# A change to a kernel

A Trainium2 kernel in raw Bass. Each change is traced through the code before it is run; then its result is given, and at the end why.

## The inputs

From the reference program:

~~~python
kernel_name = 'mk_adj_ffn_d2_adj_r2_c61b6f'
~~~

The reference program's inputs, by name, type and shape:

~~~text
x: float32 [128, 64, 128]
adj: float32 [128, 64, 64]
L0_gnn_epsilon: float32 []
L0_gnn_W1: float32 [128, 512]
L0_gnn_b1: float32 [512]
L0_gnn_rms_weight: float32 [512]
L0_gnn_W2: float32 [512, 128]
L0_gnn_b2: float32 [128]
L0_ffn_W1: float32 [128, 512]
L0_ffn_b1: float32 [512]
L0_ffn_Wg: float32 [512, 8]
L0_ffn_bg: float32 [8]
L0_ffn_Wd: float32 [8, 512, 128]
L0_ffn_bd: float32 [8, 128]
L1_gnn_W: float32 [128, 128]
L1_gnn_b: float32 [128]
L1_ffn_Wr: float32 [128, 8]
L1_ffn_br: float32 [8]
L1_ffn_W1: float32 [8, 128, 256]
L1_ffn_b1: float32 [8, 256]
L1_ffn_W2: float32 [8, 256, 128]
L1_ffn_b2: float32 [8, 128]
L1_ffn_gamma: float32 [128]
L1_ffn_beta: float32 [128]
~~~

## The kernel

This version passes the check below. Parts that the changes do not touch are left out, as marked.

~~~python
from contextlib import ExitStack
import concourse.bass as bass
from concourse import mybir
F32 = mybir.dt.float32
F16 = mybir.dt.float16
I32 = mybir.dt.int32
U32 = mybir.dt.uint32
ALU = mybir.AluOpType
ACT = mybir.ActivationFunctionType
AX = mybir.AxisListType
P = 128
GRAPHS, NODES, D = 128, 64, 128
HID = 512
EXPERTS = 8
FF = 256
TOKENS = GRAPHS * NODES
TILES = TOKENS // P
PER = 4
GROUPS = TILES // PER
WIDE = PER * P
CH = HID // P
# ... lines 22 to 28 stand in the diff
RMS_EPS = 1e-6
CAPACITY = float(-(-TOKENS * 5 // (4 * EXPERTS)))
BATCHES = (TILES + EXPERTS + PER - 1) // PER
# ... lines 32 to 34 left out
REGION = EXPERTS * STRIDE + (BLOCKS - TILES) * P
class Group:
    LIMIT = GROUPS
    def __init__(self, i, off):
        self.i, self.off = i, off
        self.parity = off % 2
        self.half = i + off // 2
        self.n = i * 2 + off
    def plus(self, k):
        return type(self)(self.i, self.off + k)
    def live(self):
        return not isinstance(self.n, int) or 0 <= self.n < self.LIMIT
    def tile(self, t):
        return self.n * PER + t
# ... lines 49 to 52 left out
def reached(eng, sem, count):
    if not isinstance(count, int) or count > 0:
        eng.wait_ge(sem, count)
def over_groups(eng, body, lead, tail, kind=Group, ahead=1):
    pairs = (kind.LIMIT - lead - ahead) // 2
    for n in range(lead):
        body(kind(0, n))
    with eng.Fori(0, pairs) as i:
        body(kind(i, lead))
        body(kind(i, lead + 1))
    for n in range(lead + 2 * pairs, kind.LIMIT + tail):
        body(kind(0, n))
def build(nc, x_in, adj_in, eps_in, gw1_in, gb1_in, rms_in, gw2_in, gb2_in, fw1_in, fb1_in, wg_in,
# ... lines 66 to 72 left out
    class Carve:
        def __init__(self, tensor):
            self.tensor, self.at = tensor, 0
        def take(self, *shape, dt=F32):
            n = 1
            for s in shape:
                n *= s
            words = n if dt == F32 else n // 2
            v = self.tensor[:, self.at:self.at + words]
            self.at += words
            if dt == F16:
                v = v.bitcast(F16)
            if len(shape) == 2:
                v = v.rearrange("p (a b) -> p a b", b=shape[1])
            if len(shape) == 3:
                v = v.rearrange("p (a b c) -> p a b c", b=shape[1], c=shape[2])
            return v
    with ctx:
        X = sb("X", [P, TILES, D])
        XN3 = sb("XN3", [P, TILES, D])
        ROWS_IN = nc.dram_tensor("rows_in", (REGION, D), F32)
# ... lines 94 to 98 left out
        FW1 = [sb(f"FW1{s}", [P, HID], F16) for s in "HL"]
        NWT = [sb(f"NWT{s}", [P, D], F16) for s in "HL"]
        PIECE = 512
        L1_PIECE = EXPERTS
        PIECES = L1_PIECE + EXPERTS
        WEXP = sb("WEXP", [P, PIECES, 2 * PIECE + D], F16)
        W1_AT, W2_AT = (0, PIECE), (FF, PIECE + FF)
# ... lines 106 to 112 stand in the diff
            n_rows += n
        BROW = sb("BROW", [2, n_rows], F16)
        ROWS_A = row_at["nb"]
        ROWSCALE = sb("ROWSCALE", [2, 1])
        def brow(k, a, n):
            return BROW[0:2, row_at[k] + a:row_at[k] + a + n]
        IDENT = sb("IDENT", [P, P])
# ... lines 120 to 122 left out
        ONES16 = sb("ONES16", [P, P], F16)
        BEFORE16 = sb("BEFORE16", [P, P], F16)
# ... lines 125 to 128 left out
        POS = sb("POS", [P, TILES], U32)
# ... lines 130 to 132 left out
        RIOTA = sb("RIOTA", [P, EXPERTS])
# ... lines 134 to 137 left out
        FB1 = sb("FB1", [P, CH])
        FB1R = sb("FB1R", [CH, P])
        BGB = sb("BGB", [P, EXPERTS])
# ... lines 141 to 152 left out
        WORK = sb("WORK", [P, WORK_WORDS])
        PS = ctx.enter_context(nc.psum_tensor("PS", [P, 8, 512], F32))
# ... lines 155 to 157 left out
        S_GW2 = near.take(CH, D)
        late = Carve(SLOT3[:])
        S_FW1 = late.take(HID)
# ... lines 161 to 171 stand in the diff
        A_GH = [a2.take(WIDE, dt=F16) for _ in range(2)]
        A_GL = [a2.take(WIDE, dt=F16) for _ in range(2)]
        A_SS = [a2.take(1) for _ in range(2)]
# ... lines 175 to 179 left out
        A_RSTD = [a2.take(PER) for _ in range(2)]
        hidden_at = a2.at
        A_H = [a2.take(HID) for _ in range(4)]
# ... lines 183 to 217 stand in the diff
        PROB_SUM = b.take(TILES, 1)
        s_x = Carve(XN3[:, :, :].rearrange("p a b -> p (a b)"))
# ... lines 220 to 223 left out
        S_HL = [s_x.take(CH, WIDE, dt=F16) for _ in range(2)]
        assert s_x.at <= TILES * D
# ... lines 226 to 232 stand in the diff
        C_Y = [c.take(PER, D) for _ in range(2)]
        C_XN = c.take(PER, D)
# ... lines 235 to 252 left out
        D_NB = d.take(PER)
# ... lines 254 to 265 left out
        w_near, w_late = sem("weights_near"), sem("weights_late")
# ... lines 267 to 269 left out
        prep_hi, prep_done, transposed = sem("weights_hi_ready"), sem("weights_ready"), sem("weights_transposed")
        piece_scaled, piece_lo = sem("piece_scaled"), sem("piece_lo_ready")
        load = [sem("load_even"), sem("load_odd")]
        store = [sem("store_even"), sem("store_odd")]
        A = {k: sem("A_" + k) for k in (
            "mv", "veps", "rstd", "xn", "xn_hi", "xn_lo",
            "offd", "deg", "dis",
            "adjT", "adj_hi", "adj_lo",
            "agg", "agg_hi", "agg_lo",
            "h", "sq", "seps", "rs", "norm",
            "silu", "hT", "hT_hi", "hT_lo",
            "y", "x1")}
        B = {k: sem("B_" + k) for k in (
            "mv", "veps", "rstd", "nb", "xn", "xT", "xT_hi", "xT_lo",
            "h", "gelu", "logits", "lg", "step", "onehot", "rank", "pos")}
        zeroed, scattered, cleared = sem("B_zeroed"), sem("B_scattered"), sem("B_cleared")
        T = {k: sem("T_" + k) for k in ("ends", "tails", "step", "numbers", "rows", "table", "places", "z", "exp", "prob")}
        S = {k: sem("S_" + k) for k in (
            "xT", "xT_hi", "xT_lo", "h", "gelu", "h_hi", "h_lo", "y", "out")}
# ... lines 289 to 319 left out
        def _(sp):
# ... lines 321 to 335 left out
            def late_weights():
                sp.wait_ge(buffers_clear, 3)
                for dst, src in ((S_FW1, fw1_in), (S_WG, wg_in.rearrange("(c p) e -> p c e", p=P)), (S_NW, nw_in),
                                 (FB1R[:], fb1_in.rearrange("(c p) -> c p", p=P)), (BGB[:], bg_in.partition_broadcast(P)),
                                 (BR[:], br_in.partition_broadcast(P)), (GAMMA[:], gamma_in.partition_broadcast(P)),
                                 (BETA[:], beta_in.partition_broadcast(P)), (WR[:], wr_in),
# ... lines 342 to 350 stand in the diff
            def l1_expert_weights():
                sp.dma_start(S_EXP[:, L1_PIECE:, 0:FF], ew1_in.rearrange("e d f -> d e f")).then_inc(w_experts_l1, 16)
# ... lines 353 to 356 left out
            sp.wait_ge(zeroed, 1)
# ... lines 358 to 374 left out
            def s_load(q):
                rows = block_numbers(q, 1, REGION // P - 1)
# ... lines 377 to 414 left out
        def _(pool):
# ... lines 416 to 447 left out
            def ln_power(g, k, sems):
                power(NORM[k]["rs"], NORM[k]["ve"], sems["veps"], g.n + 1, sems["rstd"], PER)
            def a_rstd(g):
                power(A_RSTD[g.parity], A_VE[g.parity], A["veps"], g.n + 1, A["rstd"], PER)
            def a_offd(g):
                pool.wait_ge(load[g.parity], g.half * 48 + 48)
                reached(pool, A["deg"], g.n)
                nc.gpsimd.tensor_tensor(A_OFF, A_ADJ[g.parity], NOTI[:, :].unsqueeze(1).broadcast_to([P, PER, P]), ALU.mult).then_inc(A["offd"], 1)
            def a_xlo(g):
                j = g.parity
                pool.wait_ge(A["xn_hi"], g.n + 1)
                pool.wait_ge(A["xn"], g.n + 1)
                reached(pool, A["agg"], g.n - 1)
                nc.gpsimd.tensor_tensor(A_XL[j], A_XN[j], A_XH[j], ALU.subtract).then_inc(A["xn_lo"], 1)
# ... lines 462 to 467 stand in the diff
                        n = g.tile(t)
                        power(A_RS[t % 2], A_SE[t % 2], A["seps"], n + 1, A["rs"], 1)
# ... lines 470 to 483 stand in the diff
                                        ALU.subtract).then_inc(piece_lo, 1)
            a_offd(Group(0, 0))
            a_rstd(Group(0, 0))
# ... lines 487 to 505 stand in the diff
                    n = g.tile(t)
                    nc.gpsimd.indirect_dma_start(out=C_Y[g.parity][:, t], out_offset=None, in_=ROWS_OUT[:, :],
                                                 in_offset=bass.IndirectOffsetOnAxis(ap=POS[:, n:n + 1], axis=0)).then_inc(gathered[g.parity], 16)
# ... lines 509 to 542 left out
        def _(act):
# ... lines 544 to 558 left out
            def late_rows_hi():
                nc.scalar.activation(M_ROWB, S_ROWB, ACT.Copy, scale=ROWSCALE[:, 0:1]).then_inc(prep_hi, 1)
                nc.scalar.activation(EBIAS[:], S_EB, ACT.Copy, scale=SCALE).then_inc(prep_hi, 1)
# ... lines 562 to 567 left out
            def adj_hi(g):
                act.wait_ge(A["adjT"], g.n + 1)
                nc.scalar.activation(ADJH[:, bass.ds(g.n * PER, PER), :], PS[:, 0, :].rearrange("p (a b) -> p a b", b=P), ACT.Copy).then_inc(A["adj_hi"], 1)
            def xn_hi(g):
                act.wait_ge(A["xn"], g.n + 1)
                reached(act, A["agg"], g.n - 1)
                nc.scalar.activation(A_XH[g.parity], A_XN[g.parity], ACT.Copy).then_inc(A["xn_hi"], 1)
# ... lines 575 to 581 stand in the diff
                        n = g.tile(t)
                        act.wait_ge(A["h"], n + 1)
                        reached(act, A["rs"], n - 1)
                        reached(act, A["sq"], n - 1)
                        nc.scalar.activation(A_JUNK[t % 2], PS[:, 2 + t % 2, :], ACT.Square, scale=UNSCALE * HID ** -0.5,
                                             accum_out=A_SS[t % 2]).then_inc(A["sq"], 1)
                    if t == 0 and g.plus(1).live():
                        adj_hi(g.plus(1))
                    g1, t1 = behind(g, t, 1)
                    g2, t2 = behind(g, t, 2)
                    if g2.live():
                        n = g2.tile(t2)
                        act.wait_ge(A["hT"], n + 1)
                        reached(act, A["y"], n - 1)
                        nc.scalar.activation(A_HH[t2 % 2], PS[:, 4 + t2 % 2, :].rearrange("p (a b) -> p a b", b=P), ACT.Copy).then_inc(A["hT_hi"], 1)
                    if t == 0 and g.plus(1).live():
                        xn_hi(g.plus(1))
                    if t == 1 and g.plus(-1).live():
                        piece(g.plus(-1))
                    if g1.live():
                        n = g1.tile(t1)
                        act.wait_ge(A["norm"], n + 1)
# ... lines 604 to 652 stand in the diff
                act.wait_ge(S["xT"], q.n + 1)
                reached(act, S["h"], (q.n - 1) * CH)
                nc.scalar.activation(S_XH[q.parity], PS[:, 0, :], ACT.Copy).then_inc(S["xT_hi"], 1)
            def s_gelu(q, c):
                act.wait_ge(S["h"], q.n * CH + c + 1)
                reached(act, S["h_lo"], q.n * CH - CH + c + 1)
                nc.scalar.activation(S_H[:, c], PS[:, 1 + c, :], ACT.Gelu, bias=FB1[:, c:c + 1], scale=UNSCALE).then_inc(S["gelu"], 1)
# ... lines 660 to 710 left out
            def d_norm(g):
# ... lines 712 to 715 left out
                for t in range(PER):
                    last = nc.scalar.activation(D_NORM[g.parity][:, t], PS[:, 4 + g.parity, t * D:(t + 1) * D], ACT.Identity,
                                                bias=D_NB[:, t:t + 1], scale=NORM["D"]["rs"][:, t:t + 1])
# ... lines 719 to 732 left out
        def _(dve):
            def split_rows(dst, staged, masked):
                return nc.vector.scalar_tensor_tensor(dst, staged, SCALE, masked, ALU.mult, ALU.subtract)
            def near_lo():
# ... lines 737 to 742 left out
                nc.vector.tensor_tensor(EPSL[:], EPSI, EPSH[:], ALU.subtract).then_inc(prep_done, 1)
                dve.wait_ge(prep_hi, 1)
                split_rows(BROW[:, 0:ROWS_A], S_ROWA, M_ROWA)
                for n, (dst, src) in enumerate(((GW1, S_GW1), (GW2, S_GW2))):
                    dve.wait_ge(prep_hi, n + 2)
                    nc.vector.scalar_tensor_tensor(dst[1][:], src, SCALE, dst[0][:], ALU.mult, ALU.subtract).then_inc(prep_done, 1)
            def late_lo():
# ... lines 750 to 766 stand in the diff
                dve.drain()
                for t in range(PER):
                    last = nc.vector.bn_aggr(mv[:, t], st[:, t])
                last.then_inc(s_mv, 1)
                dve.wait_ge(s_mv, at)
                nc.vector.tensor_scalar(ve, mv[:, :, 1], LN_EPS, None, ALU.add).then_inc(s_ve, 1)
# ... lines 773 to 778 left out
            def ln_stats(g, k, sems):
                statistics(x_tile(g), NORM[k]["st"], NORM[k]["mv"], NORM[k]["ve"], sems["mv"], sems["veps"], g.n + 1)
            def ln_shift(k, at, sems):
                dve.wait_ge(sems["rstd"], at)
                nc.vector.scalar_tensor_tensor(NORM[k]["nb"], NORM[k]["mv"][:, :, 0], -1.0, NORM[k]["rs"], ALU.mult, ALU.mult).then_inc(sems["nb"], 1)
            def a_stats(g):
                dve.wait_ge(load[g.parity], g.half * 48 + 48)
                statistics(x_tile(g), A_STATS[g.parity], A_MV[g.parity], A_VE[g.parity], A["mv"], A["veps"], g.n + 1)
# ... lines 787 to 791 left out
                normalise(lambda t: A_XN[j][:, t], x_tile(g), A_MV[j], A_RSTD[j], A["xn"])
            def a_deg(g):
                dve.wait_ge(A["offd"], g.n + 1)
                nc.vector.tensor_reduce(DEG[:, bass.ds(g.n * PER, PER)], A_OFF, AX.X, ALU.add).then_inc(A["deg"], 1)
            def a_adjlo(g):
                dve.wait_ge(A["adj_hi"], g.n + 1)
                s = bass.ds(g.n * PER, PER)
                nc.vector.tensor_tensor(ADJL[:, s, :], PS[:, 0, :].rearrange("p (a b) -> p a b", b=P), ADJH[:, s, :], ALU.subtract).then_inc(A["adj_lo"], 1)
# ... lines 800 to 806 stand in the diff
                    g1, t1 = behind(g, t, 1)
# ... lines 808 to 813 stand in the diff
                        reached(dve, A["hT"], n - 3)
                        nc.vector.scalar_tensor_tensor(A_H[t1], PS[:, 2 + t1 % 2, :], A_RS[t1 % 2][:, 0:1], RMSW[:],
                                                       ALU.mult, ALU.mult).then_inc(A["norm"], 1)
                    if t == 2 and g.plus(2).live():
                        a_stats(g.plus(2))
                    if g.live():
                        dve.wait_ge(A["sq"], g.tile(t) + 1)
                        nc.vector.tensor_scalar(A_SE[t % 2], A_SS[t % 2], RMS_EPS, None, ALU.add).then_inc(A["seps"], 1)
                    if t == 3 and up.live():
                        a_agglo(up)
                    if t == 1 and up.live():
                        a_adjlo(up)
                    if g2.live():
                        n = g2.tile(t2)
                        dve.wait_ge(A["hT_hi"], n + 1)
                        reached(dve, A["y"], n - 1)
# ... lines 830 to 849 stand in the diff
            dve.wait_ge(const_done, 1)
            nc.vector.tensor_scalar(HALVES[:, 0:1], LANE[:], float(NODES), None, ALU.is_lt)
            nc.vector.tensor_scalar(HALVES[:, 1:2], LANE[:], float(NODES), None, ALU.is_ge)
            nc.vector.tensor_scalar(ROWSCALE[:], IDENT[0:2, 1:2], SCALE, None, ALU.mult).then_inc(row_scale, 1)
            a_adjlo(g0)
            a_xn(g0)
            a_deg(g0)
# ... lines 857 to 921 stand in the diff
                ins.then_inc(T["step"], 1)
                dve.wait_ge(T["step"], step[0])
# ... lines 924 to 964 left out
                nc.vector.tensor_tensor(S_XL[q.parity], PS[:, 0, :], S_XH[q.parity], ALU.subtract).then_inc(S["xT_lo"], 1)
# ... lines 966 to 1001 left out
                nc.vector.tensor_tensor(C_XL, PS[:, 0, :], C_XH, ALU.subtract).then_inc(C["xT_lo"], 1)
# ... lines 1003 to 1023 left out
                nc.vector.tensor_tensor(ADJL[:, s, :], PS[:, 1, :].rearrange("p (a b) -> p a b", b=P), ADJH[:, s, :], ALU.subtract).then_inc(E["xT_lo"], 1)
# ... lines 1025 to 1117 left out
                nc.vector.scalar_tensor_tensor(D_NB, NORM["D"]["mv"][:, :, 0], -1.0, NORM["D"]["rs"], ALU.mult, ALU.mult).then_inc(DD["nb"], 1)
# ... lines 1119 to 1121 left out
            def d_body(g):
                for t in range(PER):
                    g2, t2 = behind(g, t, 2)
                    a2, ta2 = behind(g, t, -2)
# ... lines 1126 to 1141 left out
        def _(pe):
            pe.wait_ge(const_done, 1)
            def product(dst, lhs, rhs, start=True, stop=True):
                nc.tensor.matmul(dst, lhs[0], rhs[0], start=start, stop=False)
                nc.tensor.matmul(dst, lhs[0], rhs[1], start=False, stop=False)
# ... lines 1147 to 1153 stand in the diff
            def a_aggregate(g):
# ... lines 1155 to 1163 stand in the diff
                    product(dst, lhs, adj, stop=False)
                    last = product(dst, lhs, (EPSH[:], EPSL[:]), start=False)
# ... lines 1166 to 1187 stand in the diff
                        nc.tensor.matmul(dst, ONE2[:], brow("gb1", 0, HID), start=True, stop=False)
                        product(dst, (A_GH[g.parity][:, s], A_GL[g.parity][:, s]), (GW1[0][:], GW1[1][:]), start=False).then_inc(A["h"], 1)
                    if t == 0 and up.live():
                        a_transpose(up)
                    if g2.live():
                        n = g2.tile(t2)
                        pe.wait_ge(A["silu"], n + 1)
                        reached(pe, A["hT_lo"], n - 1)
                        for c in range(CH):
                            last = nc.tensor.transpose(PS[:, 4 + t2 % 2, c * P:(c + 1) * P], A_H[t2][:, c * P:(c + 1) * P], IDENT[:])
                        last.then_inc(A["hT"], 1)
                    if g3.live():
# ... lines 1200 to 1267 stand in the diff
            nc.tensor.matmul(PS[:, 6, 0:2 * P], ONES[:], T_DIAG.rearrange("p a b -> p (a b)"), start=True, stop=True).then_inc(T["rows"], 1)
            def s_transpose(q):
# ... lines 1270 to 1289 left out
            def s_body(q):
                up = q.plus(1)
# ... lines 1292 to 1318 left out
                    nc.tensor.matmul(dst, ONE2[:], brow("nb", 0, D), start=True, stop=False)
# ... lines 1320 to 1349 left out
            nc.tensor.matmul(PS[:, 0, 0:EXPERTS], MEANT[:], WR[:], start=True, stop=True).then_inc(R["logits"], 1)
# ... lines 1351 to 1355 left out
            nc.tensor.matmul(PS[:, 2, 0:TOPK * P], ONES[:], R_DIAG[:, 0:TOPK].rearrange("p a b -> p (a b)"), start=True, stop=True).then_inc(R["rows"], 1)
            pe.wait_ge(R["diagonal"], 2)
            nc.tensor.matmul(PS[:, 5, 0:TOPK * P], ONES[:], R_DIAG[:, TOPK:].rearrange("p a b -> p (a b)"), start=True, stop=True).then_inc(R["rows"], 1)
# ... lines 1359 to 1426 left out
~~~

## The check

Each version is built for the chip and then run in the instruction-level simulator with its race detector on. The run must end, and the outputs must be finite and agree with the reference within bounds. A version can fail by a data race, a semaphore race, a deadlock, NaN or inf, wrong values, a read of memory that it has not written, or a refusal by the build. The simulator fills memory that was never written with NaN and refuses most reads of bytes that still belong to an earlier tile.

## Change 1, to the kernel above

~~~diff
--- before.py
+++ after.py
@@ -22,7 +22,8 @@
 FCH = FF // P
 TOPK = 2
 LO_ROW = 32
-WORK_WORDS = 11520
+WORK_WORDS = 12032
+LAG = 5
 SCALE = 64.0
 UNSCALE = 1.0 / SCALE
 LN_EPS = 1e-5
@@ -106,7 +107,7 @@
         assert PIECES == GROUPS and PIECE == 2 * FF == WIDE
         EBIAS = sb("EBIAS", [P, FF + D], F16)
         CHOSEN = sb("CHOSEN", [P, TILES, 2 * TOPK], F16)
-        ROWS = dict(gb1=HID, gb2=D, nb=D, bd=EXPERTS * D)
+        ROWS = dict(gb1=HID, gb2=D, nb=D)
         row_at, n_rows = {}, 0
         for k, n in ROWS.items():
             row_at[k] = n_rows
@@ -161,11 +162,30 @@
         S_WG = late.take(CH, EXPERTS)
         S_NW = late.take(D)
         S_EB = late.take(FF + D)
+        b = Carve(WORK[:, :])
+        NORM = {"B": dict(st=b.take(PER, 6), mv=b.take(PER, 2), ve=b.take(PER), rs=b.take(PER), nb=b.take(PER))}
+        B_XH = b.take(WIDE, dt=F16)
+        B_XL = b.take(WIDE, dt=F16)
+        rows_at = b.at
+        B_H = b.take(CH, WIDE)
+        LOGITS = b.take(TILES, EXPERTS)
+        LOGIT_MAX = b.take(PER, 1)
+        FIRST = b.take(PER, 1)
+        MARK = b.take(PER, EXPERTS)
+        PLACE = b.take(PER, EXPERTS)
+        ONEHOT = [b.take(PER + 1, EXPERTS, dt=F16) for _ in range(2)]
+        PLACES = b.take(TILES)
+        ZERO = b.take(D)
+        AFTER_B = b.at
+        late_rows = Carve(WORK[:, rows_at:])
+        n_late = D + EXPERTS * D
+        S_ROWB = late_rows.take(n_late)[0:2, :]
+        M_ROWB = late_rows.take(n_late, dt=F16)[0:2, :]
         WORK_A = WORK_WORDS - 3 * WIDE
         a = Carve(WORK[:, WORK_A:])
         A_ADJ = [a.take(PER, P) for _ in range(2)]
         A_OFF = a.take(PER, P)
-        a2 = Carve(WORK[:, 0:WORK_A])
+        a2 = Carve(WORK[:, AFTER_B:WORK_A])
         A_XN = [a2.take(PER, D) for _ in range(2)]
         A_XH = [a2.take(PER, D, dt=F16) for _ in range(2)]
         A_XL = [a2.take(PER, D, dt=F16) for _ in range(2)]
@@ -183,35 +203,21 @@
         A_HH = [a2.take(CH, P, dt=F16) for _ in range(2)]
         A_HL = [a2.take(CH, P, dt=F16) for _ in range(2)]
         A_JUNK = [a2.take(HID, dt=F16) for _ in range(2)]
-        rows = Carve(WORK[:, hidden_at:])
+        rows = Carve(WORK[:, AFTER_B + hidden_at:])
         S_ROWA = rows.take(ROWS_A)[0:2, :]
         M_ROWA = rows.take(ROWS_A, dt=F16)[0:2, :]
         EPSI = rows.take(P)
-        S_ROWB = a2.take(n_rows - ROWS_A)[0:2, :]
-        M_ROWB = a2.take(n_rows - ROWS_A, dt=F16)[0:2, :]
-        assert a2.at <= WORK_A
-        b = Carve(WORK[:, :])
-        NORM = {"B": dict(st=b.take(PER, 6), mv=b.take(PER, 2), ve=b.take(PER), rs=b.take(PER), nb=b.take(PER))}
-        B_XH = b.take(WIDE, dt=F16)
-        B_XL = b.take(WIDE, dt=F16)
-        B_H = b.take(CH, WIDE)
-        LOGITS = b.take(TILES, EXPERTS)
-        LOGIT_MAX = b.take(PER, 1)
-        FIRST = b.take(PER, 1)
-        MARK = b.take(PER, EXPERTS)
-        PLACE = b.take(PER, EXPERTS)
-        ONEHOT = [b.take(PER + 1, EXPERTS, dt=F16) for _ in range(2)]
+        assert AFTER_B + a2.at <= WORK_A
+        b = Carve(WORK[:, AFTER_B:])
         T_COUNT, T_BLOCKS, T_MASK = b.take(EXPERTS), b.take(EXPERTS), b.take(EXPERTS)
         T_FULL = b.take(EXPERTS, ROWS_OF)
         T_SUM = [b.take(2 * EXPERTS) for _ in range(2)]
         T_NUMBERS = b.take(2)
         T_BEFORE = b.take(1)
         T_DIAG = b.take(2, P)
-        PLACES = b.take(TILES)
         T_MOVE = b.take(EXPERTS)
         T_OVER = b.take(TILES, EXPERTS)
         T_PLACE = b.take(TILES)
-        ZERO = b.take(D)
         PROB_MAX = b.take(TILES, 1)
         PROB_Z = b.take(TILES, EXPERTS)
         PROB_E = b.take(TILES, EXPERTS)
@@ -226,7 +232,7 @@
         S_XH = [b.take(WIDE, dt=F16) for _ in range(2)]
         S_XL = [b.take(WIDE, dt=F16) for _ in range(2)]
         S_W = [b.take(2 * PIECE + D, dt=F16) for _ in range(PER)]
-        assert b.at <= WORK_WORDS
+        assert AFTER_B + b.at <= WORK_WORDS
         c = Carve(WORK[:, :])
         for k in ("C", "E"):
             NORM[k] = dict(st=c.take(PER, 6), mv=c.take(PER, 2), ve=c.take(PER), rs=c.take(PER), nb=c.take(PER))
@@ -342,9 +348,8 @@
                                  (S_EB[0:EXPERTS, 0:FF], eb1_in), (S_EB[0:EXPERTS, FF:FF + D], eb2_in),
                                  (S_EB[LO_ROW:LO_ROW + EXPERTS, 0:FF], eb1_in), (S_EB[LO_ROW:LO_ROW + EXPERTS, FF:FF + D], eb2_in)):
                     sp.dma_start(dst, src).then_inc(w_late, 16)
-                for name, src in (("nb", nb_in), ("bd", bd_in.rearrange("e d -> (e d)"))):
-                    at = row_at[name] - ROWS_A
-                    sp.dma_start(S_ROWB[:, at:at + ROWS[name]], src.partition_broadcast(2)).then_inc(w_late, 16)
+                for at, n, src in ((0, D, nb_in), (D, EXPERTS * D, bd_in.rearrange("e d -> (e d)"))):
+                    sp.dma_start(S_ROWB[:, at:at + n], src.partition_broadcast(2)).then_inc(w_late, 16)
                 for c in range(CH):
                     sp.dma_start(S_EXP[:, 0:EXPERTS, c * D:(c + 1) * D],
                                  wd_in.rearrange("e (c p) d -> c p e d", p=P)[c]).then_inc(w_experts_l0, 16)
@@ -462,6 +467,11 @@
             def a_deg(g):
                 pool.wait_ge(A["deg"], g.n + 1)
                 nc.gpsimd.tensor_tensor(DIS[:, bass.ds(g.n * PER, PER)], DEG[:, bass.ds(g.n * PER, PER)], NEGH[:, 0:PER], ALU.pow).then_inc(A["dis"], 1)
+            def b_scatter(g, t):
+                pool.wait_ge(B["pos"], g.n + 1)
+                n = g.tile(t)
+                nc.gpsimd.indirect_dma_start(out=ROWS_IN[:, :], out_offset=bass.IndirectOffsetOnAxis(ap=POS[:, n:n + 1], axis=0),
+                                             in_=XN3[:, n, :], in_offset=None).then_inc(scattered, 16)
             def a_body(g):
                 for t in range(PER):
                     if g.live():
@@ -470,14 +480,16 @@
                     if t == 0 and g.plus(1).live():
                         a_xlo(g.plus(1))
                         a_offd(g.plus(1))
+                    if t == 1 and g.plus(-2).live():
+                        ln_power(g.plus(-2), "B", B)
                     if t == 2 and g.plus(2).live():
                         a_rstd(g.plus(2))
                     if t == 3 and g.plus(1).live():
                         a_deg(g.plus(1))
-                    if isinstance(g.n, int) and g.n == GROUPS and t == 0:
-                        ln_power(Group(0, 0), "B", B)
                     if t == 1 and g.plus(-1).live():
                         piece_lo_part(g.plus(-1))
+                    if g.plus(-LAG).live():
+                        b_scatter(g.plus(-LAG), t)
             def piece_lo_part(g):
                 pool.wait_ge(piece_scaled, g.n + 1)
                 nc.gpsimd.tensor_tensor(WEXP[:, bass.ds(g.n, 1), PIECE:2 * PIECE], S_EXP[:, bass.ds(g.n, 1), :], WEXP[:, bass.ds(g.n, 1), 0:PIECE],
@@ -487,19 +499,8 @@
             a_xlo(Group(0, 0))
             a_deg(Group(0, 0))
             a_rstd(Group(0, 1))
-            over_groups(pool, a_body, 2, 1)
-            def b_scatter(g):
-                pool.wait_ge(B["pos"], g.n + 1)
-                for t in range(PER):
-                    n = g.tile(t)
-                    nc.gpsimd.indirect_dma_start(out=ROWS_IN[:, :], out_offset=bass.IndirectOffsetOnAxis(ap=POS[:, n:n + 1], axis=0),
-                                                 in_=XN3[:, n, :], in_offset=None).then_inc(scattered, 16)
-            for n in range(1, 3):
-                ln_power(Group(0, n), "B", B)
-            for n in range(GROUPS):
-                if n + 3 < GROUPS:
-                    ln_power(Group(0, n + 3), "B", B)
-                b_scatter(Group(0, n))
+            for n in range(GROUPS + LAG):
+                a_body(Group(0, n))
             def c_gather(g):
                 reached(pool, C["x2"], g.n - 1)
                 for t in range(PER):
@@ -575,7 +576,25 @@
             def agg_hi(g):
                 act.wait_ge(A["agg"], g.n + 1)
                 reached(act, A["h"], g.tile(-4))
-                nc.scalar.activation(A_GH[g.parity], PS[:, 1, :], ACT.Copy).then_inc(A["agg_hi"], 1)
+                nc.scalar.activation(A_GH[g.parity], PS[:, 0, :], ACT.Copy).then_inc(A["agg_hi"], 1)
+            def ln_normalise(dst, src, k, at, sems):
+                act.wait_ge(sems["nb"], at)
+                for t in range(PER):
+                    last = nc.scalar.activation(dst(t), src(t), ACT.Identity, bias=NORM[k]["nb"][:, t:t + 1], scale=NORM[k]["rs"][:, t:t + 1])
+                last.then_inc(sems["xn"], 1)
+            def tile_of(tensor, g):
+                return lambda t: tensor[:, bass.ds(g.n * PER + t, 1), :].rearrange("p a b -> p (a b)")
+            def b_norm(g):
+                act.wait_ge(piece_lo, g.n + 1)
+                ln_normalise(tile_of(XN3, g), tile_of(X, g), "B", g.n + 1, B)
+            def b_x_hi(g):
+                act.wait_ge(B["xT"], g.n + 1)
+                reached(act, B["h"], g.n * CH)
+                nc.scalar.activation(B_XH, PS[:, 7, :], ACT.Copy).then_inc(B["xT_hi"], 1)
+            def b_gelu(g, c):
+                act.wait_ge(B["h"], g.n * CH + c + 1)
+                reached(act, B["logits"], g.n)
+                nc.scalar.activation(B_H[:, c], PS[:, 1, :], ACT.Gelu, bias=FB1[:, c:c + 1], scale=UNSCALE).then_inc(B["gelu"], 1)
             def a_body(g):
                 for t in range(PER):
                     if g.live():
@@ -604,49 +623,24 @@
                         nc.scalar.activation(A_H[t1], A_H[t1], ACT.Silu).then_inc(A["silu"], 1)
                     if t == 2 and g.plus(1).live():
                         agg_hi(g.plus(1))
-                if isinstance(g.n, int) and g.n == GROUPS - 1:
+                    if t == 2 and g.plus(-2).live():
+                        b_norm(g.plus(-2))
+                    if t == 0 and g.plus(-4).live():
+                        b_gelu(g.plus(-4), CH - 1)
+                    if t > 0 and g.plus(-3).live():
+                        b_gelu(g.plus(-3), t - 1)
+                    if t == 0 and g.plus(-3).live():
+                        b_x_hi(g.plus(-3))
+                if g.n == 1:
                     late_hi()
+                    late_rows_hi()
+                    act.wait_ge(prep_done, 4)
             adj_hi(Group(0, 0))
             xn_hi(Group(0, 0))
             near_hi()
             agg_hi(Group(0, 0))
-            over_groups(act, a_body, 2, 1)
-            def ln_normalise(dst, src, k, at, sems):
-                act.wait_ge(sems["nb"], at)
-                for t in range(PER):
-                    last = nc.scalar.activation(dst(t), src(t), ACT.Identity, bias=NORM[k]["nb"][:, t:t + 1], scale=NORM[k]["rs"][:, t:t + 1])
-                last.then_inc(sems["xn"], 1)
-            def tile_of(tensor, g):
-                return lambda t: tensor[:, bass.ds(g.n * PER + t, 1), :].rearrange("p a b -> p (a b)")
-            def b_norm(g):
-                ln_normalise(tile_of(XN3, g), tile_of(X, g), "B", g.n + 1, B)
-            def b_x_hi(g):
-                act.wait_ge(B["xT"], g.n + 1)
-                reached(act, B["h"], g.n * CH)
-                nc.scalar.activation(B_XH, PS[:, 4, :], ACT.Copy).then_inc(B["xT_hi"], 1)
-            def b_gelu(g, c):
-                act.wait_ge(B["h"], g.n * CH + c + 1)
-                reached(act, B["logits"], g.n)
-                nc.scalar.activation(B_H[:, c], PS[:, 5 + c % 2, :], ACT.Gelu, bias=FB1[:, c:c + 1], scale=UNSCALE).then_inc(B["gelu"], 1)
-            def b_body(g):
-                if g.plus(1).live():
-                    for c in range(CH):
-                        b_gelu(g.plus(1), c)
-                if g.plus(2).live():
-                    b_x_hi(g.plus(2))
-                if g.plus(3).live():
-                    b_norm(g.plus(3))
-            act.wait_ge(piece_lo, PIECES)
-            b_norm(Group(0, 0))
-            late_rows_hi()
-            b_norm(Group(0, 1))
-            b_x_hi(Group(0, 0))
-            b_norm(Group(0, 2))
-            act.wait_ge(prep_done, 4)
-            for c in range(CH):
-                b_gelu(Group(0, 0), c)
-            b_x_hi(Group(0, 1))
-            over_groups(act, b_body, 2, 0, ahead=3)
+            for n in range(GROUPS + LAG):
+                a_body(Group(0, n))
             act.wait_ge(T["z"], 1)
             nc.scalar.activation(PROB_E, PROB_Z, ACT.Exp).then_inc(T["exp"], 1)
             def s_x_hi(q):
@@ -750,17 +744,18 @@
                 dve.wait_ge(prep_hi, 4)
                 nc.vector.scalar_tensor_tensor(FW1[1][:], S_FW1, SCALE, FW1[0][:], ALU.mult, ALU.subtract)
                 dve.wait_ge(transposed, 1)
-                nc.vector.tensor_copy(FB1[:], PS[:, 0, D:D + CH]).then_inc(prep_done, 1)
+                nc.vector.tensor_copy(FB1[:], PS[:, 7, D:D + CH]).then_inc(prep_done, 1)
             def late_rows_lo():
                 dve.wait_ge(prep_hi, 5)
-                split_rows(BROW[:, ROWS_A:], S_ROWB, M_ROWB)
+                split_rows(BROW[:, ROWS_A:], S_ROWB[:, 0:D], M_ROWB[:, 0:D])
+                split_rows(WEXP[0:2, 0:EXPERTS, 2 * PIECE:], S_ROWB[:, D:].rearrange("p (e d) -> p e d", d=D),
+                           M_ROWB[:, D:].rearrange("p (e d) -> p e d", d=D))
                 dve.wait_ge(prep_hi, 6)
                 rows = slice(LO_ROW, LO_ROW + EXPERTS)
                 nc.vector.scalar_tensor_tensor(EBIAS[rows, :], S_EB[rows, :], SCALE, EBIAS[rows, :], ALU.mult, ALU.subtract)
-                nc.vector.tensor_scalar(NWT[0][:], PS[:, 0, 0:D], SCALE, None, ALU.mult)
+                nc.vector.tensor_scalar(NWT[0][:], PS[:, 7, 0:D], SCALE, None, ALU.mult)
                 dve.drain()
-                nc.vector.tensor_copy(WEXP[0:2, 0:EXPERTS, 2 * PIECE:], brow("bd", 0, EXPERTS * D).rearrange("p (e d) -> p e d", d=D))
-                nc.vector.scalar_tensor_tensor(NWT[1][:], PS[:, 0, 0:D], SCALE, NWT[0][:], ALU.mult, ALU.subtract).then_inc(prep_done, 1)
+                nc.vector.scalar_tensor_tensor(NWT[1][:], PS[:, 7, 0:D], SCALE, NWT[0][:], ALU.mult, ALU.subtract).then_inc(prep_done, 1)
             def statistics(tiles, st, mv, ve, s_mv, s_ve, at):
                 for t in range(PER):
                     nc.vector.bn_stats(st[:, t], tiles(t))
@@ -800,7 +795,44 @@
             def a_agglo(g):
                 dve.wait_ge(A["agg_hi"], g.n + 1)
                 reached(dve, A["h"], g.tile(-4))
-                nc.vector.tensor_tensor(A_GL[g.parity], PS[:, 1, :], A_GH[g.parity], ALU.subtract).then_inc(A["agg_lo"], 1)
+                nc.vector.tensor_tensor(A_GL[g.parity], PS[:, 0, :], A_GH[g.parity], ALU.subtract).then_inc(A["agg_lo"], 1)
+            def b_stats(g):
+                dve.wait_ge(A["x1"], g.n + 1)
+                reached(dve, B["xn"], g.n)
+                ln_stats(g, "B", B)
+            def b_xlo(g):
+                dve.wait_ge(B["xT_hi"], g.n + 1)
+                reached(dve, B["h"], g.n * CH)
+                nc.vector.tensor_tensor(B_XL, PS[:, 7, :], B_XH, ALU.subtract).then_inc(B["xT_lo"], 1)
+            wide = [P, PER, EXPERTS]
+            STEPS = 6
+            def b_step(g, k, ins):
+                ins.then_inc(B["step"], 1)
+                dve.wait_ge(prep_done, 4)
+                dve.wait_ge(B["step"], g.n * STEPS + k)
+            def b_pick(g):
+                lg = LOGITS[:, bass.ds(g.n * PER, PER), :]
+                oh = ONEHOT[g.parity]
+                dve.wait_ge(B["logits"], g.n + 1)
+                nc.vector.tensor_tensor(lg, PS[:, 7, 0:PER * EXPERTS].rearrange("p (a b) -> p a b", b=EXPERTS),
+                                        BGB[:, :].unsqueeze(1).broadcast_to(wide), ALU.add).then_inc(B["lg"], 1)
+                dve.wait_ge(prep_done, 4)
+                dve.wait_ge(B["lg"], g.n + 1)
+                b_step(g, 1, nc.vector.tensor_reduce(LOGIT_MAX[:, :, 0], lg, AX.X, ALU.max))
+                b_step(g, 2, nc.vector.tensor_tensor(MARK, lg, LOGIT_MAX.broadcast_to(wide), ALU.is_ge))
+                b_step(g, 3, nc.vector.tensor_tensor(MARK, MARK, RIOTA[:, :].unsqueeze(1).broadcast_to(wide), ALU.mult))
+                b_step(g, 4, nc.vector.tensor_reduce(FIRST[:, :, 0], MARK, AX.X, ALU.max))
+                nc.vector.tensor_tensor(oh[:, 1:], MARK, FIRST.broadcast_to(wide), ALU.is_equal).then_inc(B["onehot"], 1)
+                dve.wait_ge(B["onehot"], g.n + 2)
+                reached(dve, B["rank"], g.n)
+                with nc.allow_low_precision("whole numbers up to 512"):
+                    nc.vector.tensor_reduce(ONEHOT[1 - g.parity][:, 0], oh.rearrange("p t e -> p e t"), AX.X, ALU.add)
+            def b_place(g):
+                dve.wait_ge(B["rank"], g.n + 1)
+                b_step(g, 5, nc.vector.tensor_tensor(PLACE, ONEHOT[g.parity][:, 1:], PS[:, 7, 0:PER * EXPERTS].rearrange("p (a b) -> p a b", b=EXPERTS), ALU.mult))
+                at = bass.ds(g.n * PER, PER)
+                b_step(g, 6, nc.vector.tensor_reduce(PLACES[:, at], PLACE, AX.X, ALU.add))
+                nc.vector.tensor_copy(POS[:, at], PLACES[:, at]).then_inc(B["pos"], 1)
             def a_body(g):
                 up = g.plus(1)
                 for t in range(PER):
@@ -808,6 +840,8 @@
                     g2, t2 = behind(g, t, 2)
                     if t == 0 and up.live():
                         a_xn(up)
+                    if t == 3 and g.plus(-1).live():
+                        a_out(g.plus(-1))
                     if g1.live():
                         n = g1.tile(t1)
                         dve.wait_ge(A["rs"], n + 1)
@@ -830,20 +864,23 @@
                         nc.vector.tensor_tensor(A_HL[t2 % 2], PS[:, 4 + t2 % 2, :].rearrange("p (a b) -> p a b", b=P), A_HH[t2 % 2], ALU.subtract).then_inc(A["hT_lo"], 1)
                     if t == 1 and up.live():
                         a_deg(up)
-                    if t == 3 and g.plus(-1).live():
-                        a_out(g.plus(-1))
-                    if isinstance(g.n, int) and g.n == GROUPS and t == 0:
-                        dve.wait_ge(A["agg"], GROUPS)
-                        dve.wait_ge(A["x1"], 1)
-                        ln_stats(g0, "B", B)
-                    if isinstance(g.n, int) and g.n == GROUPS and t == 2:
-                        ln_shift("B", 1, B)
-                if isinstance(g.n, int) and g.n == GROUPS - 1:
+                    if t == 0 and g.plus(-2).live():
+                        b_stats(g.plus(-2))
+                    if t == 0 and g.plus(-3).live():
+                        b_xlo(g.plus(-3))
+                    if t == 1 and g.plus(-4).live():
+                        b_pick(g.plus(-4))
+                    if t == 2 and g.plus(-2).live():
+                        ln_shift("B", g.n - 1, B)
+                    if t == 3 and g.plus(-4).live():
+                        b_place(g.plus(-4))
+                if g.n == 1:
                     late_lo()
+                    late_rows_lo()
             def a_out(g):
                 dve.wait_ge(A["y"], g.tile(PER))
                 s = bass.ds(g.n * PER, PER)
-                nc.vector.scalar_tensor_tensor(X[:, s, :], PS[:, 6 + g.parity, :].rearrange("p (a b) -> p a b", b=D), UNSCALE, X[:, s, :],
+                nc.vector.scalar_tensor_tensor(X[:, s, :], PS[:, 6, :].rearrange("p (a b) -> p a b", b=D), UNSCALE, X[:, s, :],
                                                ALU.mult, ALU.add).then_inc(A["x1"], 1)
             g0 = Group(0, 0)
             a_stats(g0)
@@ -857,65 +894,10 @@
             near_lo()
             a_stats(g0.plus(1))
             a_agglo(g0)
-            over_groups(dve, a_body, 2, 1)
-            def b_stats(g):
-                dve.wait_ge(A["x1"], GROUPS)
-                reached(dve, B["xn"], g.n)
-                ln_stats(g, "B", B)
-            def b_xlo(g):
-                dve.wait_ge(B["xT_hi"], g.n + 1)
-                reached(dve, B["h"], g.n * CH)
-                nc.vector.tensor_tensor(B_XL, PS[:, 4, :], B_XH, ALU.subtract).then_inc(B["xT_lo"], 1)
-            wide = [P, PER, EXPERTS]
-            STEPS = 6
-            def b_step(g, k, ins):
-                ins.then_inc(B["step"], 1)
-                dve.wait_ge(prep_done, 4)
-                dve.wait_ge(B["step"], g.n * STEPS + k)
-            def b_pick(g):
-                lg = LOGITS[:, bass.ds(g.n * PER, PER), :]
-                oh = ONEHOT[g.parity]
-                dve.wait_ge(B["logits"], g.n + 1)
-                nc.vector.tensor_tensor(lg, PS[:, 1, 0:PER * EXPERTS].rearrange("p (a b) -> p a b", b=EXPERTS),
-                                        BGB[:, :].unsqueeze(1).broadcast_to(wide), ALU.add).then_inc(B["lg"], 1)
-                dve.wait_ge(prep_done, 4)
-                dve.wait_ge(B["lg"], g.n + 1)
-                b_step(g, 1, nc.vector.tensor_reduce(LOGIT_MAX[:, :, 0], lg, AX.X, ALU.max))
-                b_step(g, 2, nc.vector.tensor_tensor(MARK, lg, LOGIT_MAX.broadcast_to(wide), ALU.is_ge))
-                b_step(g, 3, nc.vector.tensor_tensor(MARK, MARK, RIOTA[:, :].unsqueeze(1).broadcast_to(wide), ALU.mult))
-                b_step(g, 4, nc.vector.tensor_reduce(FIRST[:, :, 0], MARK, AX.X, ALU.max))
-                nc.vector.tensor_tensor(oh[:, 1:], MARK, FIRST.broadcast_to(wide), ALU.is_equal).then_inc(B["onehot"], 1)
-                dve.wait_ge(B["onehot"], g.n + 2)
-                reached(dve, B["rank"], g.n)
-                with nc.allow_low_precision("whole numbers up to 512"):
-                    nc.vector.tensor_reduce(ONEHOT[1 - g.parity][:, 0], oh.rearrange("p t e -> p e t"), AX.X, ALU.add)
-            def b_place(g):
-                dve.wait_ge(B["rank"], g.n + 1)
-                b_step(g, 5, nc.vector.tensor_tensor(PLACE, ONEHOT[g.parity][:, 1:], PS[:, 7, 0:PER * EXPERTS].rearrange("p (a b) -> p a b", b=EXPERTS), ALU.mult))
-                at = bass.ds(g.n * PER, PER)
-                b_step(g, 6, nc.vector.tensor_reduce(PLACES[:, at], PLACE, AX.X, ALU.add))
-                nc.vector.tensor_copy(POS[:, at], PLACES[:, at]).then_inc(B["pos"], 1)
-            def b_body(g):
-                if g.live():
-                    b_pick(g)
-                if g.plus(2).live():
-                    b_xlo(g.plus(2))
-                if g.plus(3).live():
-                    b_stats(g.plus(3))
-                if g.live():
-                    b_place(g)
-                if g.plus(3).live():
-                    ln_shift("B", g.n + 4, B)
             nc.vector.memset(ZERO, 0.0).then_inc(zeroed, 1)
             nc.vector.tensor_scalar(ONEHOT[0][:, 0], EXPERT_ROW[:], 1.0 / P, None, ALU.mult).then_inc(B["onehot"], 1)
-            b_stats(g0.plus(1))
-            ln_shift("B", 2, B)
-            b_xlo(g0)
-            b_stats(g0.plus(2))
-            ln_shift("B", 3, B)
-            late_rows_lo()
-            b_xlo(g0.plus(1))
-            over_groups(dve, b_body, 2, 0, ahead=3)
+            for n in range(GROUPS + LAG):
+                a_body(Group(0, n))
             step = [0]
             def table(ins):
                 step[0] += 1
@@ -1147,7 +1129,7 @@
                 return nc.tensor.matmul(dst, lhs[1], rhs[0], start=False, stop=stop)
             def a_transpose(g):
                 pe.wait_ge(load[g.parity], g.half * 48 + 48)
-                reached(pe, A["adj_lo"], g.n)
+                reached(pe, A["agg_lo"], g.n)
                 for t in range(PER):
                     last = nc.tensor.transpose(PS[:, 0, t * P:(t + 1) * P], A_ADJ[g.parity][:, t], IDENT[:])
                 last.then_inc(A["adjT"], 1)
@@ -1155,9 +1137,8 @@
                 j = g.parity
                 pe.wait_ge(A["adj_lo"], g.n + 1)
                 pe.wait_ge(A["xn_lo"], g.n + 1)
-                reached(pe, A["agg_lo"], g.n)
-                for t in range(PER):
-                    dst = PS[:, 1, t * P:(t + 1) * P]
+                for t in range(PER):
+                    dst = PS[:, 0, t * P:(t + 1) * P]
                     lhs = (A_XH[j][:, t], A_XL[j][:, t])
                     at = bass.ds(g.n * PER + t, 1)
                     adj = (ADJH[:, at, :].rearrange("p a b -> p (a b)"), ADJL[:, at, :].rearrange("p a b -> p (a b)"))
@@ -1166,22 +1147,56 @@
                 last.then_inc(A["agg"], 1)
             def late_transposes():
                 pe.wait_ge(w_late, LATE)
-                pe.wait_ge(A["adj_lo"], GROUPS)
-                nc.tensor.transpose(PS[:, 0, 0:D], S_NW, IDENT[:])
-                nc.tensor.transpose(PS[:, 0, D:D + CH], FB1R[:], IDENT[0:CH, 0:CH]).then_inc(transposed, 1)
+                nc.tensor.transpose(PS[:, 7, 0:D], S_NW, IDENT[:])
+                nc.tensor.transpose(PS[:, 7, D:D + CH], FB1R[:], IDENT[0:CH, 0:CH]).then_inc(transposed, 1)
+            def four_transposes(bank, src, out_sem):
+                for t in range(PER):
+                    last = nc.tensor.transpose(PS[:, bank, t * P:(t + 1) * P], src(t), IDENT[:])
+                last.then_inc(out_sem, 1)
+            def b_transpose(g):
+                pe.wait_ge(B["xn"], g.n + 1)
+                reached(pe, B["pos"], g.n - 1)
+                four_transposes(7, lambda t: XN3[:, bass.ds(g.n * PER + t, 1), :].rearrange("p a b -> p (a b)"), B["xT"])
+            def b_hidden(g, c):
+                pe.wait_ge(B["xT_lo"], g.n + 1)
+                reached(pe, B["gelu"], g.n * CH + c)
+                s = slice(c * P, (c + 1) * P)
+                product(PS[:, 1, :], (FW1[0][:, s], FW1[1][:, s]), (B_XH, B_XL)).then_inc(B["h"], 1)
+            def b_logits(g):
+                pe.wait_ge(B["gelu"], g.n * CH + CH)
+                if g.plus(1).live():
+                    pe.wait_ge(B["xT_lo"], g.n + 2)
+                for t in range(PER):
+                    s = slice(t * P, (t + 1) * P)
+                    for c in range(CH):
+                        last = nc.tensor.matmul(PS[:, 7, t * EXPERTS:(t + 1) * EXPERTS], B_H[:, c, s], S_WG[:, c],
+                                                start=(c == 0), stop=(c == CH - 1))
+                last.then_inc(B["logits"], 1)
+            def b_rank(g):
+                pe.wait_ge(B["onehot"], g.n + 2)
+                oh = ONEHOT[g.parity]
+                nc.tensor.matmul(PS[:, 7, 0:PER * EXPERTS], BEFORE16[:], oh[:, 1:].rearrange("p t e -> p (t e)"), start=True, stop=False)
+                for t in range(PER):
+                    last = nc.tensor.matmul(PS[:, 7, t * EXPERTS:PER * EXPERTS], ONES16[:], oh[:, t:t + 1].broadcast_to([P, PER - t, EXPERTS]),
+                                            start=False, stop=(t == PER - 1))
+                last.then_inc(B["rank"], 1)
             def a_body(g):
                 up = g.plus(1)
                 for t in range(PER):
                     g2, t2 = behind(g, t, 2)
                     g3, t3 = behind(g, t, 3)
+                    if t == 0 and g.plus(-4).live():
+                        b_hidden(g.plus(-4), CH - 1)
+                    if t == 1 and g.plus(-4).live():
+                        b_logits(g.plus(-4))
+                    if t > 0 and g.plus(-3).live():
+                        b_hidden(g.plus(-3), t - 1)
                     if t == 2 and up.live():
                         a_aggregate(up)
                     if g.live():
                         n = g.tile(t)
                         if t == 0:
                             pe.wait_ge(A["agg_lo"], g.n + 1)
-                            if isinstance(g.n, int) and g.n == GROUPS - 1:
-                                late_transposes()
                         reached(pe, A["norm"], n - 1)
                         dst = PS[:, 2 + t % 2, :]
                         s = slice(t * P, (t + 1) * P)
@@ -1200,68 +1215,26 @@
                         n = g3.tile(t3)
                         pe.wait_ge(A["hT_lo"], n + 1)
                         if t3 == 0:
-                            reached(pe, A["x1"], g3.n - 1)
-                        dst = PS[:, 6 + g3.parity, t3 * D:(t3 + 1) * D]
+                            reached(pe, A["x1"], g3.n)
+                        dst = PS[:, 6, t3 * D:(t3 + 1) * D]
                         nc.tensor.matmul(dst, ONE2[:], brow("gb2", 0, D), start=True, stop=False)
                         for c in range(CH):
                             last = product(dst, (A_HH[t3 % 2][:, c], A_HL[t3 % 2][:, c]), (GW2[0][:, c], GW2[1][:, c]), start=False, stop=(c == CH - 1))
                         last.then_inc(A["y"], 1)
+                    if t == 2 and g.plus(-4).live():
+                        b_rank(g.plus(-4))
+                    if t == 3 and g.plus(-2).live():
+                        b_transpose(g.plus(-2))
+                if g.n == 1:
+                    late_transposes()
+                    pe.wait_ge(prep_done, 5)
             g0 = Group(0, 0)
             a_transpose(g0)
             pe.wait_ge(prep_done, 1)
             a_aggregate(g0)
             pe.wait_ge(prep_done, 3)
-            over_groups(pe, a_body, 2, 1)
-            def four_transposes(bank, src, out_sem):
-                for t in range(PER):
-                    last = nc.tensor.transpose(PS[:, bank, t * P:(t + 1) * P], src(t), IDENT[:])
-                last.then_inc(out_sem, 1)
-            def b_transpose(g):
-                pe.wait_ge(B["xn"], g.n + 1)
-                reached(pe, B["xT_lo"], g.n)
-                four_transposes(4, lambda t: XN3[:, bass.ds(g.n * PER + t, 1), :].rearrange("p a b -> p (a b)"), B["xT"])
-            def b_hidden(g, c):
-                pe.wait_ge(B["xT_lo"], g.n + 1)
-                reached(pe, B["gelu"], g.n * CH + c - 1)
-                s = slice(c * P, (c + 1) * P)
-                product(PS[:, 5 + c % 2, :], (FW1[0][:, s], FW1[1][:, s]), (B_XH, B_XL)).then_inc(B["h"], 1)
-            def b_logits(g):
-                pe.wait_ge(B["gelu"], g.n * CH + CH)
-                reached(pe, B["lg"], g.n)
-                for t in range(PER):
-                    s = slice(t * P, (t + 1) * P)
-                    for c in range(CH):
-                        last = nc.tensor.matmul(PS[:, 1, t * EXPERTS:(t + 1) * EXPERTS], B_H[:, c, s], S_WG[:, c],
-                                                start=(c == 0), stop=(c == CH - 1))
-                last.then_inc(B["logits"], 1)
-            def b_rank(g):
-                pe.wait_ge(B["onehot"], g.n + 2)
-                reached(pe, B["pos"], g.n)
-                oh = ONEHOT[g.parity]
-                nc.tensor.matmul(PS[:, 7, 0:PER * EXPERTS], BEFORE16[:], oh[:, 1:].rearrange("p t e -> p (t e)"), start=True, stop=False)
-                for t in range(PER):
-                    last = nc.tensor.matmul(PS[:, 7, t * EXPERTS:PER * EXPERTS], ONES16[:], oh[:, t:t + 1].broadcast_to([P, PER - t, EXPERTS]),
-                                            start=False, stop=(t == PER - 1))
-                last.then_inc(B["rank"], 1)
-            def b_body(g):
-                if g.live():
-                    b_logits(g)
-                if g.plus(1).live():
-                    for c in range(CH):
-                        b_hidden(g.plus(1), c)
-                if g.plus(2).live():
-                    b_transpose(g.plus(2))
-                if g.live():
-                    b_rank(g)
-            pe.wait_ge(A["hT_lo"], TILES)
-            b_transpose(g0)
-            pe.wait_ge(prep_done, 4)
-            pe.wait_ge(A["x1"], GROUPS)
-            for c in range(CH):
-                b_hidden(g0, c)
-            b_transpose(g0.plus(1))
-            for n in range(GROUPS):
-                b_body(Group(0, n))
+            for n in range(GROUPS + LAG):
+                a_body(Group(0, n))
             pe.wait_ge(B["pos"], GROUPS)
             nc.tensor.matmul(PS[:, 7, 0:EXPERTS], ONES16[:], ONEHOT[GROUPS % 2][:, 0], start=True, stop=True).then_inc(T["ends"], 1)
             pe.wait_ge(T["numbers"], 1)
~~~

### Trace

1. Hunks in order.
   - `WORK_WORDS` 12032 and `LAG = 5`.
   - `bd` leaves `ROWS`.
   - The B buffers are carved at the bottom of WORK, and `S_ROWB`/`M_ROWB` alias from `rows_at`. The A buffers are carved from `AFTER_B`, as are the T buffers.
   - sp's two row loads get their offsets written out.
   - Pool: `ln_power`, `b_scatter` per tile and `a_body` are unrolled 21 times.
   - ACT: aggregate moves to bank 0, and `b_norm`, `b_x_hi` (bank 7) and `b_gelu` (bank 1) are interleaved. Late work comes after body 1.
   - DVE: the same interleave, with `a_out` earlier and from bank 6. `bd` is split straight into WEXP.
   - PE: bank 0 serves adjT and agg, bank 1 B hidden, bank 6 y, and bank 7 xT, logits, rank and the late transposes. The `lg` wait in `b_logits` and the `pos ≥ g.n` wait in `b_rank` are gone.

2. Space. NORM takes 44 words, and B_XH plus B_XL take 512, so `rows_at` = 556. B_H ends at 2604, LOGITS at 3116, LOGIT_MAX/FIRST at 3124, MARK/PLACE at 3188, ONEHOT at 3228, PLACES at 3292 and ZERO at 3420, which is AFTER_B.
   The late rows take 1152 + 576 = 1728 words and end at 2284, inside B_H.
   WORK_A = 12032 − 1536 = 10496, so the A area has 7076 words. Visible A buffers come to 3072 + 2048 + 512 + 512 + 512 = 6656, plus small ones (partly left out). The growth of WORK is 2 KiB per partition; the SBUF total cannot be formed.

3. Does B_H overwrite the late rows too soon? The first `b_gelu(0,0)` is in body 3, t = 1, and needs `B["h"]`. PE issues that after `pe.wait_ge(prep_done, 5)`, whose fifth increment ends `late_rows_lo`. The rows have been read by then.

4. Row split: `ROWSCALE` is (0, 64). Row 0 becomes f16(64x), and row 1 becomes 64x minus the f16 copy. Writing that into `WEXP[0:2, 0:8, 1024:]` has shape [2, 8, 128] on both sides, in SBUF and starting at partition 0. The values equal the old split plus copy.

5. Late work after body 1. ACT's `late_hi` and `late_rows_hi` bring `prep_hi` to 4, 5, 6. PE's `late_transposes` increments `transposed`. DVE's `late_lo` waits for prep_hi 4 and transposed, then gives prep_done 4. ACT waits for 4, and PE for 5.
   Does something in a body 1 need another engine's body 2? PE's `a_aggregate(2)` needs `adj_lo` 3 (DVE body 1, t = 1) and `xn_lo` 3 (Pool body 1). Nothing reaches forward. Where sp calls `late_weights` is left out, but `piece(0)` in ACT body 1 already needed the expert loads issued after it in that function. No cycle is seen.

6. Bank 0. Transpose of g+1 in PE body g waits `agg_lo ≥ g+1`, so group g's aggregate has been read. The aggregate waits `adj_lo ≥ g+2`, and ADJL follows ADJH. Each alternation is closed for ACT and DVE both.

7. Bank 6. y(g,0) in body g, t = 3 waits `x1 ≥ g`. `a_out(g-1)` in DVE body g, t = 3 waits `y ≥ 4g`, met by PE body g, t = 2. No circle; the last is `a_out(15)` in body 16.

8. Bank 1. `b_hidden(k,c)` waits `gelu ≥ 4k+c`, so the preceding chunk is read. `b_gelu(k,c)` waits `logits ≥ k` before rewriting B_H. Body 4: hidden(0,3), gelu(0,3), logits(0), hidden(1,0), gelu(1,0): it advances.

9. XN3 also holds the staged expert pieces. `b_norm(k)` waits `piece_lo ≥ k+1`, and region k is 512 words, the size of piece k. `b_scatter(k)` comes after `B["pos"] ≥ k+1`, which follows xn through xT and logits. How the `cleared` DMA relates to ROWS_IN is left out; neither printed version of `b_scatter` waits for it.

10. Bank 7, trip by trip. Body g holds xT(g-3), then logits(g-4), rank(g-4), then xT(g-2).
    Body 10: DVE `b_xlo(7)` at t = 0 gives xT_lo 8. PE `b_logits(6)` at t = 1 waits for gelu 28 and xT_lo 8. DVE `b_pick(6)` reads it. PE `b_rank(6)` at t = 2 waits onehot 8, after the logits read. DVE `b_place(6)` at t = 3 gives pos 7. PE `b_transpose(8)` waits `pos ≥ 7`. All closed.

11. What orders logits(k) after `b_place(k-1)`, which reads rank(k-1) from the same columns? The transpose of k+1, earlier on PE, which waited `pos ≥ k`. For k = 6 that is `b_transpose(7)` in body 9, waiting pos 6. Closed for every k with a group k+1.

12. The last trip is k = 15, body 19. There is no transpose of group 16. The newest one, `b_transpose(15)` in body 17, waited `pos ≥ 14`, covering places 0 to 13 only. Then:
    - PE body 18: hidden(14,3), logits(14) (xT_lo 16), hidden(15,0), hidden(15,1), `b_rank(14)` into bank 7 with onehot 16, hidden(15,2).
    - DVE body 18, t = 3: `b_place(14)` waits rank 15 and reads `PS[:, 7, 0:PER * EXPERTS]`.
    - PE body 19: hidden(15,3) waits gelu 63. `b_logits(15)` waits gelu 64; `if g.plus(1).live()` is false, so no further wait. It writes `PS[:, 7, 0:32]`.

13. Could gelu 64 carry the order indirectly? ACT bodies 18 and 19 hold `b_gelu(14,3)`, `b_x_hi(15)` and `b_gelu(15,0..3)`. Their waits are on `B["h"]`, `B["logits"]` and `B["xT"]`, all PE increments. The h waits rest on xT_lo 16, given by DVE in body 18, t = 0, before `b_place(14)`. The onehot 16 wait precedes it as well. Nothing awaited by PE before this write comes after DVE's read; `B["pos"]` itself is next waited for by `pe.wait_ge(B["pos"], GROUPS)` after the loop. The old `b_logits` used bank 1, apart from rank's bank 7, so the pair is new.

14. Does time save it? DVE's read usually comes soon after rank, while PE runs two products and ACT two gelus. That is timing only. The Trainium skill's PSUM page asks for a semaphore guard by bank × quadrant between engines, and PE and VectorE touching one bank at once is a collision. Values would probably survive, but no semaphore orders the pair, and a detector working from semaphore order sees it.

15. Weighing: the space, late preparation, banks 0, 1 and 6 and the steady bank 7 rotation close. The open pair is the rank read in `b_place(14)` against the write in `b_logits(15)`, where the substitute for the removed guards ends with the transposes. No earlier fault was found. The forecast is a data race on PSUM bank 7 near the end of the B drain; the remaining doubt is whether the detector judges by order or by actual overlap.

Verdict before the run: it fails with a data race (chance of passing: 14 in 100).

### Result

The version failed with a data race.

~~~text
PsumBankConflict: PSUM bank conflict (core 0): PE WRITE(PS) and the earlier DVE READ(PS) both use PSUM bank 7, partitions 0-31, and nothing orders them: the earlier instruction is DVE instruction #807 and engine PE is only synchronized with DVE instructions through #805.
Prior Instruction I-6892 : DVE TensorTensor wait:S[B_rank]>=15 out=[dt.float32@WORK_set+3156:[[12032, 128], [1, 32]]] in=[dt.float16@WORK_set+6384:[[24064, 128], [1, 32]], dt.float32@PS_set+3584:[[4096, 128], [1, 32]]] op=AluOpType.mult  update:S[B_step]++1
Current Instruction I-11510 :  PE Matmult wait:S[B_gelu]>=64 out=[dt.float32@PS_set+3584:[[4096, 128], [1, 8]]] in=[dt.float32@SLOT3_set+512:[[2048, 128], [1, 8]], dt.float32@WORK_set+556:[[12032, 128], [1, 128]]] start_tensor_calc=True stop_tensor_calc=False tile_size=(128, 128) tile_position=(0, 0) 
~~~

## Trying a fix

Steps 12 and 13 found this fault: DVE #807, waiting `B_rank` 15, is `b_place(14)` reading PSUM bank 7, and the PE matmul waiting `B_gelu` 64 is the first of `b_logits(15)`. PE knows DVE only through #805. A repair must supply `B["pos"]` 15 before that write; the wait belongs in `b_logits`, since no transpose of group 16 exists.

~~~diff
--- before.py
+++ after.py
@@ -1165,4 +1165,5 @@
             def b_logits(g):
                 pe.wait_ge(B["gelu"], g.n * CH + CH)
+                reached(pe, B["pos"], g.n)
                 if g.plus(1).live():
                     pe.wait_ge(B["xT_lo"], g.n + 2)
~~~

The count 15 of `B["pos"]` comes from the end of `b_place(14)`, after its read of bank 7, and needs only rank 15, which PE issued in body 18, so no circle arises. For earlier groups the transpose already waited for that count. `b_rank(15)` and the `T["ends"]` matmul stay guarded by onehot 17 and pos 16. The remaining risk is a fault in the later phases, where `ZERO` and the T buffers have moved and many waits are left out. A pass is more likely than not. Chance of passing: 70 in 100.

The patched version passed the check.

The pass confirms that the wait for `B["pos"]` closes the pair, and no further fault showed in the later phases that the forecast left open. The patched version was not run on a chip. The patch cures the fault: for groups 1 to 14 it repeats an order already held, and it gives up only the overlap of `b_logits(15)` with `b_place(14)`. The try's "must supply" is too strong: the read in `b_place(14)` itself raises `B["step"]` to 89, and a wait for that count before the write would order the pair as well.

## Why change 1 failed

The deciding rule is the Trainium skill's PSUM rule: accesses of two engines to one bank and quadrant need an order that semaphores carry. By that page, actual overlap raises `PSUM_COLLISION` and can return wrong reads, so a chip is exposed whenever the two overlap (not run). Before the change, logits and rank had separate banks, with `reached(pe, B["lg"], g.n)` guarding bank 1 and `reached(pe, B["pos"], g.n)` in `b_rank` guarding bank 7.

The trace in hindsight. Step 12 decided it by running the last group by hand, and step 13 by ruling out an indirect order. Step 2's SBUF total, step 5's place of the `late_weights` call, and step 9's place of `S_EXP` in XN3 and its `cleared` DMA rested on left-out lines. Step 2 missed that the printed lines give the change in the total: `BROW` loses `EXPERTS * D` = 1024 F16 columns, 2 KiB per partition, which offsets the growth of WORK. The result settles step 15's doubt: the checker judges by order. The patched version passes with one added wait, so in the simulator the open points of steps 2, 5 and 9 cause no failure.

To carry over. When a change puts two uses into one PSUM bank and lets a later group's instruction carry the wait between them, run the last group by hand: that instruction does not exist there, so unless some other wait carries the order, the bank needs its own.
